# A change to a kernel

A Trainium2 kernel in Tile for eight cores. Each change is traced through the code before it is run; then its result is given, and at the end why.

## The inputs

From the reference program:

~~~python
kernel_name = 'mk_decoder_postln_d1_seqx_r4_bb1e98'
~~~

The reference program's inputs, by name, type and shape, before any split over the cores:

~~~text
x: bfloat16 [4, 1024, 256]
ctx_1024: bfloat16 [4, 77, 256]
L0_attn_Wq: bfloat16 [256, 256]
L0_attn_bq: bfloat16 [256]
L0_attn_Wk: bfloat16 [256, 256]
L0_attn_bk: bfloat16 [256]
L0_attn_Wv: bfloat16 [256, 256]
L0_attn_bv: bfloat16 [256]
L0_attn_Wo: bfloat16 [256, 256]
L0_attn_bo: bfloat16 [256]
L0_attn_layerscale: bfloat16 [256]
L0_xattn_wq_w: bfloat16 [256, 256]
L0_xattn_wq_b: bfloat16 [256]
L0_xattn_wk_w: bfloat16 [256, 256]
L0_xattn_wk_b: bfloat16 [256]
L0_xattn_wv_w: bfloat16 [256, 256]
L0_xattn_wv_b: bfloat16 [256]
L0_xattn_dense_w: bfloat16 [256, 256]
L0_xattn_dense_b: bfloat16 [256]
L0_ffn_W_r: bfloat16 [256, 256]
L0_ffn_W_k: bfloat16 [256, 256]
L0_ffn_W_v: bfloat16 [256, 256]
L0_ffn_mu_r: bfloat16 [256]
L0_ffn_mu_k: bfloat16 [256]
~~~

## The kernel

This version passes the check below.

~~~python
import math
import ml_dtypes
import numpy as np
import concourse.bass as bass
import concourse.tile as tile
from concourse import mybir
from concourse.kernels.custom_comms.operand import DstId, remote_transfer
from concourse.libnrt import PhysicalAddress, get_dma_mask_from_physical, logical_to_physical_core_id
BF = mybir.dt.bfloat16
F32 = mybir.dt.float32
I32 = mybir.dt.int32
AF = mybir.ActivationFunctionType
OP = mybir.AluOpType
ET = mybir.EngineType
AX = mybir.AxisListType.X
VECS = ["L0_attn_bq", "L0_attn_bk", "L0_attn_bv", "L0_attn_bo", "L0_attn_layerscale",
        "L0_xattn_wq_b", "L0_xattn_wk_b", "L0_xattn_wv_b", "L0_xattn_dense_b",
        "L0_ffn_mu_r", "L0_ffn_mu_k"]
MATS = ["L0_attn_Wk", "L0_attn_Wo", "L0_attn_Wv", "L0_attn_Wq",
        "L0_xattn_wk_w", "L0_xattn_wv_w", "L0_xattn_wq_w", "L0_xattn_dense_w",
        "L0_ffn_W_r", "L0_ffn_W_k", "L0_ffn_W_v"]
NK = 77
CH = 128
NCH = 5
ROWS = 8 * NK
HB = [0, 1, 3, 4, 5]
EPS = 1e-5
LOGIT_LIMIT = 76.0
ORDER = None
def input_shard_spec():
    return {"x": (("core_a", "core_b"), None, None),
            "ctx_1024": (("core_a", "core_b"), None, None)}
def _tables():
    bf = ml_dtypes.bfloat16
    ident = np.eye(128, dtype=np.float32)
    hm = np.zeros((128, 8), np.float32)
    for e in range(128):
        hm[e, e // 16] = 1
    rm = np.zeros((128, 2, NCH, 3), np.float32)
    for c in range(NCH):
        for p in range(CH):
            r = c * CH + p
            if r < ROWS:
                rm[p, :, c, r // NK - HB[c]] = 1
    tab = np.concatenate([ident, hm, rm.reshape(128, -1)], 1).astype(bf)
    sel = np.zeros((8, 8), np.float32)
    for r in range(1, 8, 2):
        sel[r, r - 1] = 1
    hind = np.zeros((32, 2, NCH * CH), np.float32)
    for h in range(16):
        hind[h, h // 8, (h % 8) * NK:(h % 8 + 1) * NK] = 1
        hind[16 + h] = hind[h]
    return tab, sel.astype(bf), hind.reshape(32, -1).astype(bf)
class Program:
    def __init__(self):
        self.steps = []
    def add(self, kind, fn):
        self.steps.append((kind, fn))
    def engine(self, kind, eng):
        prog = self
        class Recorder:
            def __getattr__(self, name):
                def call(*a, **k):
                    prog.add(kind, lambda: getattr(eng, name)(*a, **k))
                return call
        return Recorder()
    def issue(self, order):
        for i in order or range(len(self.steps)):
            self.steps[i][1]()
def kernel(tc: tile.TileContext, ins: dict, outs: list) -> None:
    nc = tc.nc
    x, ctxd, out = ins["x"], ins["ctx_1024"], outs[0]
    tab_np, sel_np, hind_np = _tables()
    tab_d = nc.inline_tensor(tab_np, name="ktab")
    sel_d = nc.inline_tensor(sel_np, name="ksel")
    hind_d = nc.inline_tensor(hind_np, name="khind")
    NT = tab_np.shape[1]
    prog = Program()
    V, S, G_ = prog.engine("V", nc.vector), prog.engine("S", nc.scalar), prog.engine("G", nc.gpsimd)
    SP = prog.engine("SP", nc.sync)
    mmr = nc.tensor.matmul
    with tc.sbuf_pool(name="sb", bufs=1) as sb, tc.psum_pool(name="ps", bufs=1) as pp:
        banks = [pp.tile([128, 512], F32, name=f"bank{i}") for i in range(8)]
        uniq = [0]
        def T(shape, dt=BF, name="t"):
            uniq[0] += 1
            return sb.tile(shape, dt, name=f"{name}_{uniq[0]}")
        def pe(*mms):
            def go():
                for o, l, r, st, sp in mms:
                    mmr(o, l, r, start=st, stop=sp)
            prog.add("P", go)
        halfp = nc.tensor.partition_id() % 2
        ones = T([128, 512], BF, "ones")
        V.memset(ones[:], 1.0)
        lnS = T([128, 1], F32, "lnS")
        V.memset(lnS[:], -math.log(1024.0))
        warm = T([128, 1], F32, "warm")
        S.activation(warm[:], lnS[:], AF.Sigmoid)
        mhalf = T([128, 8], F32, "mhalf")
        V.memset(mhalf[:], -0.5)
        tab = T([128, NT], BF, "tab")
        xn = T([128, 8, 256], BF, "xn")
        xv = x[0].rearrange("(i p) d -> p i d", p=128)
        W = {m: T([128, 2, 256], BF, m) for m in MATS}
        rowsA = T([5, 256], BF, "rowsA")
        rowsB = T([len(VECS) - 5, 256], BF, "rowsB")
        ctxn = T([NK, 256], BF, "ctxn")
        selt = T([128, 8], BF, "selt")
        hind = T([32, 2 * NCH * CH], BF, "hind")
        def loadw(eng, m):
            eng.dma_start(out=W[m][:], in_=ins[m][:, :].rearrange("(c p) d -> p c d", p=128))
        SP.dma_start(out=xn[:, 0:4, :], in_=xv[:, 0:4, :])
        S.dma_start(out=tab[:], in_=tab_d[:, :])
        SP.dma_start(out=xn[:, 4:8, :], in_=xv[:, 4:8, :])
        loadw(S, "L0_attn_Wk")
        SP.dma_start(out=rowsA[1:2, :], in_=ins["L0_attn_bk"][:].unsqueeze(0))
        SP.dma_start(out=rowsA[4:5, :], in_=ins["L0_attn_layerscale"][:].unsqueeze(0))
        loadw(S, "L0_attn_Wq")
        loadw(SP, "L0_attn_Wo")
        loadw(SP, "L0_attn_Wv")
        SP.dma_start(out=ctxn[:], in_=ctxd[0])
        for m in MATS[4:]:
            loadw(SP, m)
        for i, n in enumerate(VECS):
            if n in ("L0_attn_bk", "L0_attn_layerscale"):
                continue
            dst = rowsA[i:i + 1, :] if i < 5 else rowsB[i - 5:i - 4, :]
            G_.dma_start(out=dst, in_=ins[n][:].unsqueeze(0))
        def tables():
            pid = nc.sync.partition_id()
            nc.sync.dma_start(out=selt[:], in_=sel_d[bass.ds(pid, 1), :].partition_broadcast(128))
            nc.sync.dma_start(out=hind[:], in_=hind_d[:, :])
        prog.add("SP", tables)
        ident = tab[:, 0:128]
        hmask = tab[:, 128:136]
        rmask = tab[:, 136:136 + 30]
        def filler(n=1, w=512):
            for _ in range(n):
                pe((banks[7][:, 0:w], ones[:, 0:128], ones[:, 0:w], True, True))
        filler(4)
        cen = T([128, 2, 256], BF, "cen")
        V.memset(cen[:], -1.0 / 256)
        for c in range(2):
            V.tensor_scalar_add(cen[:, c, c * 128:(c + 1) * 128], ident, -1.0 / 256)
        def tmat(src, rhs, k):
            p = banks[k]
            pe(*[(p[:, dc * 256:(dc + 1) * 256], src[:, ec, dc * 128:(dc + 1) * 128], rhs[:, ec, :], ec == 0, ec == 1)
                 for dc in range(2) for ec in range(2)])
            return p
        def tplain(src, k):
            p = banks[k]
            pe(*[(p[:, dc * 256 + ec * 128:dc * 256 + ec * 128 + 128], src[:, ec, dc * 128:(dc + 1) * 128], ident,
                  True, True) for dc in range(2) for ec in range(2)])
            return p
        def wtile(name):
            return T([128, 2, 256], BF, name)
        def f2(t):
            return t[:].rearrange("p c e -> p (c e)")
        xT = T([128, 2, 1024], BF, "xT")
        WkT, WqT = wtile("WkT"), wtile("WqT")
        for b in range(2):
            for dc in range(2):
                p = banks[b * 2 + dc]
                pe(*[(p[:, i * 128:(i + 1) * 128], xn[:, b * 4 + i, dc * 128:(dc + 1) * 128], ident, True, True)
                     for i in range(4)])
                (V.tensor_copy if dc == 0 else S.copy)(xT[:, dc, b * 512:(b + 1) * 512], p[:])
            if b == 0:
                filler(1, 384)
                S.copy(f2(WkT), tmat(W["L0_attn_Wk"], cen, 4)[:])
        cols = T([128, 2, 16], F32, "cols")
        colb = T([128, 2, 16], BF, "colb")
        def mkcols(rows, lo, n, bank):
            cp = banks[bank]
            pe(*[(cp[:, dc * 16:dc * 16 + n], rows[:, dc * 128:dc * 128 + 128], ident[0:n, 0:n], True, True)
                 for dc in range(2)])
            V.tensor_copy(cols[:, :, lo:lo + n], cp[:, 0:32].rearrange("p (c n) -> p c n", c=2)[:, :, 0:n])
            V.tensor_copy(colb[:, :, lo:lo + n], cols[:, :, lo:lo + n])
        mkcols(rowsA, 0, 5, 6)
        bp = banks[6][:, 32:34]
        pe(*[(bp[:, ec:ec + 1], cen[:, c, ec * 128:(ec + 1) * 128], colb[:, c, 1:2], c == 0, c == 1)
             for ec in range(2) for c in range(2)])
        bkc = T([128, 2], F32, "bkc")
        V.tensor_copy(bkc[:], bp[:, 0:2])
        D = wtile("Dm")
        for c in range(2):
            V.tensor_scalar_mul(D[:, c, :], cen[:, c, :], cols[:, c, 4:5])
        WoD, WvoT = wtile("WoD"), wtile("WvoT")
        S.copy(f2(WqT), tmat(W["L0_attn_Wq"], cen, 5)[:])
        S.copy(f2(WoD), tmat(W["L0_attn_Wo"], D, 4)[:])
        kc = T([128, 2, 1024], BF, "kc")
        ksq = T([128, 2, 1024], BF, "ksq")
        def keys(b):
            for ec in range(2):
                p = banks[b * 2 + ec]
                pe(*[(p[:], WkT[:, dc, ec * 128:(ec + 1) * 128], xT[:, dc, b * 512:(b + 1) * 512], dc == 0, dc == 1)
                     for dc in range(2)])
                kk = kc[:, ec, b * 512:(b + 1) * 512]
                if ec == 0:
                    V.tensor_scalar_add(kk, p[:], bkc[:, ec:ec + 1])
                else:
                    S.activation(kk, p[:], AF.Identity, bias=bkc[:, ec:ec + 1])
                V.tensor_tensor(ksq[:, ec, b * 512:(b + 1) * 512], kk, kk, OP.mult)
        keys(0)
        def rsqrt(var, n):
            t = T([128, n], F32, "ve")
            G_.tensor_scalar_add(t[:], var[:], EPS)
            r = T([128, n], F32, "rs")
            G_.tensor_tensor(r[:], t[:], mhalf[:, 0:n], OP.pow)
            return r
        def norm_tile(yb, dsts, evac, bank, off=0):
            var = T([128, 1], F32, "var")
            S.activation(T([128, 256], BF, "junk")[:], yb, AF.Square, scale=1.0 / 16, accum_out=var[:])
            r = rsqrt(var, 1)
            dg = T([128, 128], BF, "dg")
            V.tensor_scalar_mul(dg[:], ident, r[:])
            o = banks[bank][:, off:off + 256]
            pe(*[(o[:, c * 128:(c + 1) * 128], yb[:, c * 128:(c + 1) * 128], dg[:], True, True) for c in range(2)])
            evac(dsts, o[:, 0:256].rearrange("p (c t) -> p c t", c=2))
            return r
        def xq(dc, t):
            return xT[:, dc, bass.ds(halfp * 512 + t * 128, 128)]
        qT = T([128, 2, 512], BF, "qT")
        def query(g, ev, bank, bank2):
            p = banks[bank]
            for j in range(2):
                o = p[:, j * 256:(j + 1) * 256]
                pe(*[(o, xq(dc, g * 2 + j), WqT[:, dc, :], dc == 0, False) for dc in range(2)],
                   *[(o, colb[:, c, 0:1].to_broadcast([128, 128]), cen[:, c, :], False, c == 1) for c in range(2)])
            yb = T([128, 2, 256], BF, "qb")
            ev(yb[:].rearrange("p j e -> p (j e)"), p[:])
            var = T([128, 2], F32, "qvar")
            for j in range(2):
                S.activation(T([128, 256], BF, "junk")[:], yb[:, j, :], AF.Square, scale=1.0 / 16, accum_out=var[:, j:j + 1])
            r = rsqrt(var, 2)
            o = banks[bank2]
            for j in range(2):
                dg = T([128, 128], BF, "dg")
                V.tensor_scalar_mul(dg[:], ident, r[:, j:j + 1])
                pe(*[(o[:, c * 256 + j * 128:c * 256 + (j + 1) * 128], yb[:, j, c * 128:(c + 1) * 128], dg[:], True, True)
                     for c in range(2)])
            ev(qT[:, :, g * 256:(g + 1) * 256], o[:].rearrange("p (c t) -> p c t", c=2))
        query(1, S.copy, 5, 7)
        keys(1)
        V.tensor_copy(f2(WvoT), tmat(W["L0_attn_Wv"], WoD, 4)[:])
        rk = T([128, 8], F32, "rk")
        rk0 = T([128, 8], F32, "rk0")
        for b in range(2):
            rp = banks[6][:, 64 + b * 32:96 + b * 32]
            pe(*[(rp[:, i:i + 1], ksq[:, ec, (b * 4 + i) * 128:(b * 4 + i) * 128 + 128], ones[:, 0:1], ec == 0, ec == 1)
                 for i in range(4) for ec in range(2)])
            V.tensor_scalar_add(rk0[:, b * 4:b * 4 + 4], rp[:, 0:4], 256 * EPS)
            G_.tensor_tensor(rk[:, b * 4:b * 4 + 4], rk0[:, b * 4:b * 4 + 4], mhalf[:, 0:4], OP.pow)
        bp = banks[4]
        pe(*[(bp[:, 0:256], colb[:, c, 2:3].to_broadcast([128, 128]), WoD[:, c, :], c == 0, c == 1) for c in range(2)])
        pe(*[(bp[:, 256:512], colb[:, c, 3:4].to_broadcast([128, 128]), D[:, c, :], c == 0, c == 1) for c in range(2)])
        bvoo = T([128, 512], F32, "bvoo")
        V.tensor_copy(bvoo[:], bp[:])
        bvo, boo = bvoo[:, 0:256], bvoo[:, 256:512]
        v2 = T([128, 8, 256], BF, "v2")
        for i in range(0, 8, 2):
            p = banks[i // 2]
            for u in range(2):
                pe(*[(p[:, u * 256:(u + 1) * 256], xT[:, dc, (i + u) * 128:(i + u + 1) * 128], WvoT[:, dc, :],
                      dc == 0, dc == 1) for dc in range(2)])
            V.tensor_tensor(v2[:, i:i + 2, :], p[:].rearrange("p (u e) -> p u e", u=2),
                            bvo.unsqueeze(1).to_broadcast([128, 2, 256]), OP.add)
        x1T = T([128, 2, 512], BF, "x1T")
        y1, r1, y2, r2, aos = [None] * 4, [None] * 4, [None] * 4, [None] * 4, [None] * 4
        def attention(g):
            at = T([128, 8, 256], BF, "at")
            acc = banks[4 if g else 7]
            for i in range(0, 8, 2):
                p = banks[(0, 1, 6)[i // 2 % 3]]
                for u in range(2):
                    pe(*[(p[:, u * 256:u * 256 + 256], kc[:, ec, (i + u) * 128:(i + u + 1) * 128],
                          qT[:, ec, g * 256:(g + 1) * 256], ec == 0, ec == 1) for ec in range(2)])
                for u in range(2):
                    S.activation(at[:, i + u, :], p[:, u * 256:u * 256 + 256], AF.Sigmoid, bias=lnS[:],
                                 scale=rk[:, i + u:i + u + 1])
                if i == 0:
                    pe(*[(acc[:, j * 256:j * 256 + 256], xq(dc, g * 2 + j), cen[:, dc, :], j + dc == 0, False)
                         for j in range(2) for dc in range(2)])
                for u in range(2):
                    pe(*[(acc[:, j * 256:j * 256 + 256], at[:, i + u, j * 128:(j + 1) * 128], v2[:, i + u, :],
                          False, i + u == 7 and j == 1) for j in range(2)])
            for j in range(2):
                t = g * 2 + j
                y1[t] = T([128, 256], BF, "y1b")
                V.tensor_tensor(y1[t][:], acc[:, j * 256:j * 256 + 256], boo, OP.add)
                r1[t] = norm_tile(y1[t][:], x1T[:, :, t * 128:(t + 1) * 128], V.tensor_copy, 5, j * 256)
        query(0, V.tensor_copy, 5, 7)
        attention(1)
        mkcols(rowsB, 5, 6, 2)
        wkT, wvT, wqT = wtile("wkT"), wtile("wvT"), wtile("wqT")
        V.tensor_copy(f2(wkT), tplain(W["L0_xattn_wk_w"], 3)[:])
        ctxT = T([128, 2, 3, NK], BF, "ctxT")
        p = banks[2]
        pe(*[(p[:, c * 128:c * 128 + NK], ctxn[:, c * 128:(c + 1) * 128], ident[0:NK, 0:NK], True, True)
             for c in range(2)])
        for c in range(2):
            V.tensor_copy(ctxT[:, c, :, :], p[:, c * 128:c * 128 + NK].unsqueeze(1).to_broadcast([128, 3, NK]))
        V.tensor_copy(f2(wqT), tplain(W["L0_xattn_wq_w"], 3)[:])
        p = banks[2]
        pe(*[(p[:, ec * 128:ec * 128 + NK], wkT[:, c, ec * 128:(ec + 1) * 128], ctxT[:, c, 0, :], c == 0, c == 1)
             for ec in range(2) for c in range(2)])
        kT = T([128, 2, NK], BF, "kT")
        Kbd = T([128, 2, NCH * CH], BF, "Kbd")
        G_.memset(Kbd[:, :, ROWS:], 0.0)
        for ec in range(2):
            V.tensor_scalar_add(kT[:, ec, :], p[:, ec * 128:ec * 128 + NK], cols[:, ec, 6:7])
            G_.tensor_tensor(Kbd[:, ec, 0:ROWS].rearrange("p (h k) -> p h k", h=8),
                             kT[:, ec, :].unsqueeze(1).to_broadcast([128, 8, NK]),
                             hmask.unsqueeze(2).to_broadcast([128, 8, NK]), OP.mult)
        q2 = [None, None]
        def xquery(g):
            p = banks[4 if g else 5]
            for hf in range(2):
                pe(*[(p[:, hf * 256:(hf + 1) * 256], wqT[:, dc, hf * 128:(hf + 1) * 128],
                      x1T[:, dc, g * 256:(g + 1) * 256], dc == 0, dc == 1) for dc in range(2)])
            q2[g] = T([128, 2, 256], BF, "q2")
            for hf in range(2):
                V.tensor_scalar_add(q2[g][:, hf, :], p[:, hf * 256:(hf + 1) * 256], cols[:, hf, 5:6])
        p = banks[3]
        pe(*[(p[:, hf * 128:(hf + 1) * 128], wqT[:, c, hf * 128:(hf + 1) * 128], wqT[:, c, hf * 128:(hf + 1) * 128],
              c == 0, c == 1) for hf in range(2) for c in range(2)])
        gram = T([128, 2, 128], BF, "gram")
        for hf in range(2):
            V.tensor_tensor(gram[:, hf, :].rearrange("p (h e) -> p h e", h=8),
                            p[:, hf * 128:(hf + 1) * 128].rearrange("p (h e) -> p h e", h=8),
                            hmask.unsqueeze(2).to_broadcast([128, 8, 16]), OP.mult)
        p = banks[2]
        pe(*[(p[:, hf * 128:hf * 128 + NK], gram[:, hf, :], kT[:, hf, :], True, True) for hf in range(2)])
        kk2 = T([128, 2, 2, NK], BF, "kk2")
        for hf in range(2):
            V.tensor_tensor(kk2[:, hf, 0, :], kT[:, hf, :], p[:, hf * 128:hf * 128 + NK], OP.mult)
            V.tensor_scalar_mul(kk2[:, hf, 1, :], kT[:, hf, :], cols[:, hf, 5:6])
        p = banks[3]
        pe(*[(p[0:8, hf * 256:hf * 256 + 2 * NK], hmask, kk2[:, hf].rearrange("p a k -> p (a k)"), True, True)
             for hf in range(2)])
        pg = p[0:8, :].rearrange("p (f n) -> p f n", f=2)
        n2, cb = pg[:, :, 0:NK], pg[:, :, NK:2 * NK]
        ca = T([8, 2, NK], F32, "ca")
        V.tensor_scalar(ca[:], cb, 1.01, None, OP.mult)
        cn = T([8, 2, NK], F32, "cn")
        V.tensor_scalar(cn[:], ca[:], -1.0, None, OP.mult)
        V.tensor_tensor(ca[:], ca[:], cn[:], OP.max)
        room = T([8, 2, NK], F32, "room")
        V.tensor_scalar(room[:], ca[:], -1.0, 4.0 * LOGIT_LIMIT, OP.mult, OP.add)
        V.tensor_scalar(room[:], room[:], 0.0, None, OP.max)
        V.tensor_tensor(room[:], room[:], room[:], OP.mult)
        over = T([8, 2, NK], F32, "over")
        V.scalar_tensor_tensor(over[:], n2, 264.0, room[:], OP.mult, OP.is_gt)
        ocnt = T([8, 1], F32, "ocnt")
        V.tensor_reduce(ocnt[:], over[:], mybir.AxisListType.XY, OP.max)
        ocb = T([8, 1], BF, "ocb")
        V.tensor_copy(ocb[:], ocnt[:])
        p = banks[2]
        pe((p[0:1, 0:1], ocb[:], ones[0:8, 0:1], True, True))
        flag = T([1, 1], I32, "flag")
        V.tensor_copy(flag[:], p[0:1, 0:1])
        bad = []
        prog.add("L", lambda: bad.append(nc.values_load(flag[0:1, 0:1], engines=[ET.PE, ET.Activation, ET.DVE],
                                                        min_val=0, max_val=8)))
        attention(0)
        xquery(1)
        x2T = T([128, 2, 513], BF, "x2T")
        hsend = T([128, 2], BF, "hsend")
        hall = T([128, 8, 2], BF, "hall")
        P = [T([CH, 10, 256], BF, "P") for _ in range(2)]
        def probs(g):
            for c2 in range(5):
                p = banks[(0, 1, 6, 0, 1)[c2]]
                for u in range(2):
                    hf, cc = divmod(c2 * 2 + u, NCH)
                    pe((p[:, u * 256:(u + 1) * 256], Kbd[:, hf, cc * CH:(cc + 1) * CH], q2[g][:, hf, :], True, True))
                S.activation(P[g][:, c2 * 2:c2 * 2 + 2, :].rearrange("p a b -> p (a b)"), p[:], AF.Exp, scale=0.25)
        negm = T([128, 2, 32], BF, "negm")
        mx = T([128, 16], F32, "mx")
        mrest = T([128, 16], F32, "mrest")
        nmT = T([32, 256], BF, "nmT")
        def true_max(g):
            with tc.If(bad[0] > 0):
                b0, b1 = banks[0], banks[1]
                for j in range(2):
                    for hf in range(2):
                        for c in range(2):
                            w = 4 * NK
                            mmr(b0[:, 0:w], q2[g][:, hf, j * 128:(j + 1) * 128], Kbd[:, hf, c * w:(c + 1) * w],
                                start=True, stop=True)
                            nc.vector.tensor_reduce(mx[:, hf * 8 + c * 4:hf * 8 + c * 4 + 4],
                                                    b0[:, 0:w].rearrange("p (h k) -> p h k", h=4), AX, OP.max)
                    nc.vector.tensor_scalar_mul(negm[:, j, 0:16], mx[:], -1.0)
                    nc.vector.tensor_tensor(mrest[:], mx[:], negm[:, j, 0:16], OP.add)
                    nc.vector.tensor_scalar_mul(negm[:, j, 16:32], mrest[:], -1.0)
                    mmr(b1[0:32, j * 128:(j + 1) * 128], negm[:, j, :], ident, start=True, stop=True)
                    nc.vector.tensor_copy(nmT[:, j * 128:(j + 1) * 128], b1[0:32, j * 128:(j + 1) * 128])
                for n in range(2 * NCH):
                    hf, cc = divmod(n, NCH)
                    mmr(b0[:, 0:256], Kbd[:, hf, cc * CH:(cc + 1) * CH], q2[g][:, hf, :], start=True, stop=False)
                    mmr(b0[:, 0:256], hind[:, (hf * NCH + cc) * CH:(hf * NCH + cc + 1) * CH], nmT[:], start=False, stop=True)
                    nc.scalar.activation(P[g][:, n, :], b0[:, 0:256], AF.Exp, scale=0.25)
        probs(1)
        prog.add("I", lambda: true_max(1))
        xquery(0)
        V.tensor_copy(f2(wvT), tplain(W["L0_xattn_wv_w"], 3)[:])
        vp = banks[2]
        for hf in range(2):
            pe(*[(vp[0:CH, (hf * NCH + c) * 48:(hf * NCH + c + 1) * 48],
                  ctxT[:, cc, :, :].rearrange("p a b -> p (a b)")[:, (c * CH) % NK:(c * CH) % NK + CH],
                  wvT[:, cc, hf * 128 + HB[c] * 16:hf * 128 + HB[c] * 16 + 48], cc == 0, cc == 1)
                 for c in range(NCH) for cc in range(2)])
        VW = T([CH, 10, 3, 17], BF, "VW")
        V.tensor_tensor(VW[:, :, :, 0:16].rearrange("p a b j -> p (a b) j"),
                        vp[0:CH, 0:480].rearrange("p (a j) -> p a j", j=16),
                        rmask.unsqueeze(2).to_broadcast([CH, 30, 16]), OP.mult)
        G_.tensor_copy(VW[:, :, :, 16:17].rearrange("p a b j -> p (a b) j"), rmask.unsqueeze(2))
        VW0 = T([CH, 2, 8, 17], BF, "VW0")
        G_.memset(VW0[:], 0.0)
        for hf in range(2):
            G_.tensor_copy(VW0[:, hf, 0:3, :], VW[:, hf * NCH, :, :])
        dT = wtile("dT")
        S.copy(f2(dT), tmat(W["L0_xattn_dense_w"], cen, 3)[:])
        p = banks[2]
        pe(*[(p[0:1, 0:256], colb[:, c, 8:9], cen[:, c, :], c == 0, False) for c in range(2)],
           *[(p[0:1, 0:256], colb[:, c, 7:8], dT[:, c, :], False, c == 1) for c in range(2)])
        drow = T([128, 256], BF, "drow")
        G_.memset(drow[:], 0.0)
        S.copy(drow[0:1, :], p[0:1, 0:256])
        def weighted(t):
            g, j = divmod(t, 2)
            p = banks[2 + j]
            for hf in range(2):
                mms = []
                for c in range(NCH):
                    l = P[g][:, hf * NCH + c, j * 128:(j + 1) * 128]
                    if c == 0:
                        mms.append((p[:, hf * 136:hf * 136 + 136], l, VW0[:, hf].rearrange("p a b -> p (a b)"), True, False))
                    else:
                        mms.append((p[:, hf * 136 + HB[c] * 17:hf * 136 + HB[c] * 17 + 51], l,
                                    VW[:, hf * NCH + c].rearrange("p a b -> p (a b)"), False, c == NCH - 1))
                pe(*mms)
            pv = p[:, 0:272].rearrange("p (h e) -> p h e", e=17)
            rd = T([128, 16], F32, "rd")
            V.reciprocal(rd[:], pv[:, :, 16])
            ao = T([128, 256], BF, "ao")
            V.tensor_tensor(ao[:].rearrange("p (h e) -> p h e", e=16), pv[:, :, 0:16],
                            rd[:].unsqueeze(2).to_broadcast([128, 16, 16]), OP.mult)
            aos[t] = ao
        weighted(3)
        weighted(2)
        probs(0)
        prog.add("I", lambda: true_max(0))
        omu = T([128, 2, 2], F32, "omu")
        V.tensor_scalar(omu[:], cols[:, :, 9:11], -1.0, 1.0, OP.mult, OP.add)
        WrA, WrB, WfA, WfB = wtile("WrA"), wtile("WrB"), wtile("WfA"), wtile("WfB")
        for src, a, b, vi in (("L0_ffn_W_k", WfA, WfB, 1), ("L0_ffn_W_r", WrA, WrB, 0)):
            p = tplain(W[src], 4)
            for c in range(2):
                S.mul(a[:, c, :], p[:, c * 256:(c + 1) * 256], cols[:, c, 9 + vi:10 + vi])
                V.tensor_scalar_mul(b[:, c, :], p[:, c * 256:(c + 1) * 256], omu[:, c, vi:vi + 1])
        WfV = wtile("WfV")
        S.mul(f2(WfV), tplain(W["L0_ffn_W_v"], 4)[:], 0.5)
        def dense(t, b0):
            ao = aos[t]
            p = banks[b0]
            aoT = T([128, 256], BF, "aoT")
            pe(*[(p[:, c * 128:(c + 1) * 128], ao[:, c * 128:(c + 1) * 128], ident, True, True) for c in range(2)])
            S.copy(aoT[:], p[:, 0:256])
            filler()
            pe(*[(p[:, 256:512], aoT[:, c * 128:(c + 1) * 128], dT[:, c, :], c == 0, False) for c in range(2)],
               (p[:, 256:512], ones[:, 0:128], drow[:], False, True))
            y2[t] = T([128, 256], BF, "y2b")
            V.scalar_tensor_tensor(y2[t][:], y1[t][:], r1[t][:], p[:, 256:512], OP.mult, OP.add)
            filler()
            r2[t] = norm_tile(y2[t][:], x2T[:, :, 1 + t * 128:1 + (t + 1) * 128], V.tensor_copy, b0)
        mine = T([128, 4, 256], BF, "mine")
        every = T([128, 8, 4, 256], BF, "every")
        def ffn(t, b0, b1):
            o1 = 1 + t * 128
            pk = banks[b0]
            AB = ((0, o1), (1, o1 - 1))
            for ec in range(2):
                pe(*[(pk[:, ec * 128:(ec + 1) * 128], (WfA, WfB)[s][:, dc, ec * 128:(ec + 1) * 128], x2T[:, dc, o:o + 128],
                      s + dc == 0, s + dc == 2) for s, o in AB for dc in range(2)])
            kr = T([128, 256], BF, "kr")
            S.activation(kr[:], pk[:, 0:256], AF.Relu)
            ka = T([128, 256], BF, "ka")
            V.tensor_tensor(ka[:], kr[:], kr[:], OP.mult)
            pr = banks[b1]
            pe(*[(pr[:, 0:256], x2T[:, dc, o:o + 128], (WrA, WrB)[s][:, dc, :], s + dc == 0, s + dc == 2)
                 for s, o in AB for dc in range(2)])
            th = T([128, 256], F32, "th")
            S.activation(th[:], pr[:, 0:256], AF.Tanh, scale=0.5)
            pv = pk[:, 256:512]
            pe(*[(pv[:, 0:256], ka[:, dc * 128:(dc + 1) * 128], WfV[:, dc, :], dc == 0, dc == 1) for dc in range(2)])
            u = T([128, 256], F32, "u")
            V.scalar_tensor_tensor(u[:], th[:], 1.0, pv[:, 0:256], OP.add, OP.mult)
            y3 = T([128, 256], F32, "y3")
            ssum = T([128, 1], F32, "ssum")
            V.scalar_tensor_tensor(y3[:], y2[t][:], r2[t][:], u[:], OP.mult, OP.add, accum_out=ssum[:])
            ssq = T([128, 1], F32, "ssq3")
            S.activation(T([128, 256], BF, "junk")[:], y3[:], AF.Square, scale=1.0 / 16, accum_out=ssq[:])
            mean = T([128, 1], F32, "mean")
            V.tensor_scalar_mul(mean[:], ssum[:], 1.0 / 256)
            msq = T([128, 1], F32, "msq")
            V.scalar_tensor_tensor(msq[:], mean[:], -1.0, mean[:], OP.mult, OP.mult)
            vv = T([128, 1], F32, "vv")
            G_.tensor_scalar(vv[:], ssq[:], msq[:], EPS, OP.add, OP.add)
            r = T([128, 1], F32, "r3")
            G_.tensor_tensor(r[:], vv[:], mhalf[:, 0:1], OP.pow)
            V.tensor_scalar(mine[:, t, :], y3[:], mean[:], r[:], OP.subtract, OP.mult)
        dense(3, 5)
        V.tensor_copy(hsend[:], x2T[:, :, 512])
        cctx = tc.collective(replica_groups=[list(range(8))], shared_outs=[hall[:], every[:]], sems=5)
        cc = cctx.__enter__()
        def send_halo():
            cc.remote_dma_broadcast_einops(hall[:], hsend[:], remote_sem=cc.sems[4], repeat="R p f -> S p R f")
            cc.wait_inc(cc.sems[4], 16, acquire=[hall[:]])
        prog.add("GH", send_halo)
        dense(2, 6)
        weighted(0)
        weighted(1)
        dense(0, 0)
        dense(1, 1)
        hm = T([128, 2, 8], F32, "hm")
        V.tensor_tensor(hm[:], hall[:].rearrange("p r c -> p c r"), selt[:].unsqueeze(1).to_broadcast([128, 2, 8]), OP.mult)
        hr = T([128, 2], F32, "hr")
        V.tensor_reduce(hr[:], hm[:], AX, OP.add)
        V.tensor_copy(x2T[:, :, 0], hr[:])
        outv = out[:, :, :].flatten_outer_dims().rearrange("(r j p) d -> p r j d", r=8, j=4, p=128)
        ffn(3, 4, 5)
        def send_all():
            cc.remote_dma_broadcast_einops(every[:, :, 3, :], mine[:, 3, :], remote_sem=cc.sems[3], repeat="R p f -> S p R f")
            cc.wait_inc(cc.sems[3], 16, acquire=[every[:, :, 3, :]])
        prog.add("GB", send_all)
        def gather_to_rank0(tiles, early=()):
            for arm in tc.SwitchCoreId([ET.Pool, ET.SP], n=256):
                rank = arm.logical % 8
                root = logical_to_physical_core_id(arm.logical - rank, arm.node_id_4 & 1, trn_type="TRN2")
                pa = PhysicalAddress.from_phys(root)
                mask = get_dma_mask_from_physical(arm.pa.phys, root)
                for t in tiles:
                    cc.remote_dma_fused([remote_transfer(
                        dst_ids=[DstId(rid=pa.rid, pnc=pa.pnc)], dma_engine_mask=mask,
                        remote_sem=cc.sems[t].sem, src=mine[:, t, :], dst=every[:, rank, t, :])])
                if rank == 0:
                    total = 0
                    for r in range(8):
                        ph = logical_to_physical_core_id(arm.logical + r, arm.node_id_4 & 1, trn_type="TRN2")
                        total += bin(get_dma_mask_from_physical(ph, root)).count("1")
                    for t in tiles:
                        cc.wait_inc(cc.sems[t], total, acquire=[every[:, :, t, :]])
                    for t in (*early, *tiles):
                        nc.sync.dma_start(out=outv[:, :, t, :], in_=every[:, :, t, :])
        ffn(0, 0, 3)
        ffn(2, 6, 2)
        prog.add("GS", lambda: gather_to_rank0((0, 2), (3,)))
        ffn(1, 1, 5)
        prog.add("GS", lambda: gather_to_rank0((1,)))
        prog.issue(ORDER)
        cctx.__exit__(None, None, None)
~~~

## The check

Each version is built for the chip and then run in the instruction-level simulator with its race detector on. The run must end, and the outputs must be finite and agree with the reference within bounds. A version can fail by a data race, a semaphore race, a deadlock, NaN or inf, wrong values, a read of memory that it has not written, or a refusal by the build. The simulator fills memory that was never written with NaN and refuses most reads of bytes that still belong to an earlier tile. Tile gives a tile its slot at its first write; tiles of one tag take their slots in the order in which the code first writes them, while other ready work may be reordered; a deadlock over slots is found when the kernel is built. The race detector takes semaphore waits and drains, with what follows from them, as order. Queue order serves between TensorE's matmuls and transposes, except in the row-tile case below; on another engine it does not order a compute instruction's write after an earlier compute instruction's read, whatever the distance. It also counts as data races, when nothing orders them, two engines on one PSUM bank and 32-partition quadrant, reads included; two matmuls from different row tiles of one tiling mode into one bank and quadrant; and two Pool instructions in which different Q7 cores both read or both write the same 16 partitions, the cores being counted from each operand's start partition. A wait on an engine's compute instruction covers its earlier compute instructions. Most reads of SBUF or PSUM bytes last written under another tensor's name are refused, padding included.

## Change 1, to the kernel above

~~~diff
--- before.py
+++ after.py
@@ -26,7 +26,27 @@
 HB = [0, 1, 3, 4, 5]
 EPS = 1e-5
 LOGIT_LIMIT = 76.0
-ORDER = None
+ORDER = [
+    4, 5, 6, 7, 8, 9, 10, 11, 12, 13, 14, 15, 16, 17, 18, 19, 20, 21, 22, 23, 24, 25, 26, 27, 28, 29, 30, 1,
+    35, 0, 3, 31, 2, 32, 33, 34, 42, 37, 40, 36, 38, 41, 39, 47, 45, 48, 43, 46, 56, 44, 49, 57, 50, 60, 51,
+    55, 169, 54, 264, 52, 270, 63, 53, 263, 61, 58, 64, 62, 66, 59, 65, 67, 84, 68, 86, 81, 85, 69, 70, 107,
+    87, 82, 88, 92, 93, 83, 95, 71, 96, 94, 72, 78, 108, 73, 79, 74, 98, 99, 75, 80, 101, 76, 109, 102, 77,
+    89, 104, 97, 111, 105, 123, 110, 100, 119, 112, 106, 120, 113, 126, 121, 127, 90, 103, 161, 91, 122, 132,
+    116, 133, 162, 128, 158, 138, 139, 129, 159, 114, 124, 296, 160, 140, 115, 125, 117, 134, 166, 118, 163,
+    130, 135, 131, 164, 141, 136, 137, 165, 142, 167, 168, 143, 170, 208, 144, 174, 171, 195, 151, 145, 196,
+    175, 202, 152, 176, 203, 172, 197, 146, 199, 179, 181, 147, 204, 177, 200, 153, 198, 148, 178, 154, 149,
+    180, 209, 205, 150, 214, 173, 210, 182, 155, 215, 211, 183, 156, 201, 184, 216, 206, 185, 207, 186, 217,
+    157, 212, 213, 187, 188, 234, 189, 218, 219, 190, 235, 191, 220, 192, 258, 236, 221, 227, 238, 222, 239,
+    259, 244, 228, 223, 241, 242, 311, 240, 229, 224, 314, 193, 230, 237, 267, 243, 231, 225, 194, 226, 250,
+    268, 247, 245, 248, 232, 246, 260, 233, 261, 249, 251, 297, 262, 254, 252, 255, 298, 269, 266, 265, 256,
+    325, 299, 271, 328, 257, 345, 300, 348, 357, 301, 253, 283, 284, 272, 273, 285, 280, 281, 274, 276, 275,
+    277, 282, 286, 287, 278, 309, 279, 288, 289, 290, 302, 291, 292, 293, 360, 310, 294, 312, 303, 295, 304,
+    339, 340, 335, 313, 305, 336, 323, 341, 315, 337, 342, 324, 316, 338, 355, 317, 326, 306, 356, 343, 318,
+    358, 327, 344, 319, 329, 346, 359, 307, 320, 330, 361, 331, 347, 308, 321, 332, 322, 349, 362, 333, 363,
+    334, 350, 364, 374, 351, 365, 370, 375, 366, 371, 352, 401, 372, 402, 373, 353, 367, 403, 368, 376, 354,
+    405, 404, 377, 407, 369, 406, 378, 417, 386, 380, 379, 408, 387, 390, 381, 409, 388, 382, 418, 411, 383,
+    412, 389, 421, 419, 384, 391, 392, 422, 420, 385, 393, 410, 423, 394, 413, 424, 414, 395, 396, 397, 425,
+    398, 427, 399, 426, 428, 415, 429, 400, 430, 416, 431, 432]
 def input_shard_spec():
     return {"x": (("core_a", "core_b"), None, None),
             "ctx_1024": (("core_a", "core_b"), None, None)}
@@ -558,5 +578,6 @@
         prog.add("GS", lambda: gather_to_rank0((0, 2), (3,)))
         ffn(1, 1, 5)
         prog.add("GS", lambda: gather_to_rank0((1,)))
-        prog.issue(ORDER)
+        with tc.manual_schedule():
+            prog.issue(ORDER)
         cctx.__exit__(None, None, None)
~~~

### Trace

1. Hunk 1 replaces `ORDER = None` with a list of step indices; `issue` then runs `self.steps[i][1]()` in that order. It touches the issue order of every buffer, of banks 0 to 7 and of the collective steps. No shape, tag or operand changes. Hunk 2 wraps `prog.issue(ORDER)` in `with tc.manual_schedule():`. `cctx.__exit__` stays outside it.

2. Number the steps. `filler(4)` is 31-34, cen 35-37, the xT loop 38-48, `mkcols(rowsA)` 49-51, D 54-55, `keys(0)` 60-65, `query(1)` 66-77, `keys(1)` 78-83, rk 86-91, bvoo 92-94, v2 95-106, `query(0)` 107-118, `attention(1)` 119-157. Cross weights run 158-193, `values_load` is 194, `attention(0)` 195-233, `xquery(1)` 234-237, `probs(1)` 238-252, `true_max(1)` 253, `xquery(0)` 254-257, VW and drow 258-271. `weighted(3)` and `weighted(2)` are 272-279, `probs(0)` 280-294, `true_max(0)` 295, FFN weights 296-308, `dense(3)` 309-320, hsend 321, halo 322, `dense(2)` 323-334, `weighted(0)` and `weighted(1)` 335-342, `dense(0)` and `dense(1)` 343-366, halo select 367-369, `ffn(3)` 370-384, `send_all` 385, `ffn(0)` 386-400, `ffn(2)` 401-415, gather 416, `ffn(1)` 417-431, gather 432. The total is 433. The list's largest index is 432, so the index range fits. Indices that appear out of place (169, 264, 270, 263, 296, 311, 314, 325, 328, 345, 348, 357, 360) do appear once each.

3. Tile derives dependencies from the issue order, so the question is whether a reader is issued before its writer, or a bank's new writer before its old reader. Start: 1, 35, 0, 3, 31, 2. The memset of ones (0) precedes the first filler; lnS (1) precedes warm (2). `37` and `36` follow 35 and precede 43. 40 and 38 fill banks 1 and 0, 41 and 39 read them; 47 and 45 fill banks 3 and 2, 48 and 46 read them. 44 (WkT) comes before 60. Closed.

4. Bank 5 early: 56 writes, 57 reads, 66 and 67 write, 68 reads, 107 and 108 write, 109 reads, 149 writes, 150 reads. Bank 4: 43/44, 58/59, 84/85, 92-93/94, then 123. Bank 6: 49/50, 52/53, 86/87, 89/90, then 132. Each writer comes after the prior reader. Is 84 early? It needs WoD, which 59 writes just before it. Closed.

5. Is 123, the accumulator seed, dangerous when moved ahead of 119? `j + dc == 0` starts only its first matmul and clears bank 4; 94 has read that bank already. The adders follow as 124, 125, 130, 131, 136, 137, 142, 143, with no other bank 4 writer between. The PSUM page of the Trainium skill says another group's `first_mm` in this bank would clear the bits and lose the sums; none is issued. The same test for bank 7: 115, 117 and their reader 118 precede 199; then 200, 201, 206, 207, 212, 213, 218, 219. The first later filler, 311, follows both readers 220 and 227. Closed by that placement.

6. Scores and v2 share banks 0 and 1. Bank 0: 95-96/97, 119-120/121-122, 138-139/140-141, 195-196/197-198, 214-215/216-217, 238-239/240. Bank 1: 98-99/100, 126-127/128-129, 202-203/204-205, 241-242/243. Bank 6: 132-133/134-135, 208-209/210-211, 244-245/246. 208 is issued ahead of 195, but qT of group 0 is complete at 118, earlier. Scales hold: 88 precedes 121; 91 precedes 134. Closed.

7. Bank 3: 104-105/106, 161/162, 166/167, 174/175-176, 182/183 and 189, 258/259, 267/268. Is n2 still live when 258 is issued? `over` (189), the last reader of `n2`, comes before it. Bank 2: 101-102/103, 158/159, 163/164-165, 168/170 and 172, 177/178 and 180, 192/193, 260-261/262, 269/271. 193 stands between 192 and 260; 194 follows 193. Closed.

8. The late Kbd writes: 169 and 171 precede 238; 173 precedes hf 1's first use, 250. q2 hf 0 (236) precedes 238, and hf 1 (237) precedes 250 and 245. Splitting 244 from 245 is safe, as each matmul has its own start and 246 reads after both.

9. `true_max(1)` (253) rewrites P[1] and banks 0 and 1. All of `probs(1)` is issued before it: the last readers are 249 and 252. The next users, 283 and 280, follow. 272, the first use of P[1], follows too. `true_max(0)` (295) comes after 291 and 294 and before 339 and 335; 355 and 343 reuse banks 1 and 0 later. `bad` is filled by 194. No overwrite is lost.

10. VW and drow: 263, 264 and 270 move early. 263 writes only column 16, 262 writes 0:16, and 266/265 come after all three. 270 precedes 271, so row 0 is not zeroed afterwards. drow and dT precede 312. Bank 4: 297/298-301, 302/303-306, 307/308, then 370. Closed.

11. The tail: 374 precedes 370 and reads x2T 384:513; 334 (tile 2) and 320 (tile 3) are already issued. 401 reads from column 256, supplied by 366. 417 reads column 128, supplied by 354; 386 needs column 0, supplied by 369. 405 takes bank 2 after 337 and 338; 390 takes bank 3 after 341 and 342; 421 takes bank 5 after 375. Does each variance see both terms? 379 and 381 precede 382; 410 and 412 precede 413; 395 and 397 precede 398; 426 and 428 precede 429. Closed.

12. Communication: 321 precedes 322, 322 precedes 367; 384 precedes 385; 415 and 400 precede 416; 431 precedes 432. 385 precedes 416, so the early store of tile 3 follows its `wait_inc`. All cores use one list, and sends precede their waits. Every dependency points backwards in one sequence, so in-order queues following it contain no cycle.

13. Races: the DMAs, Pool partitions and tiles are those already present. The language gives Tile the semaphores and serializes same-bank pairs of two engines within one tile; S and V reading bank 4 at 298 and 299 fall under that. How `manual_schedule` treats these dependencies, the If blocks and the collective's ready signals is not printed, and the Trainium skill does not say; nothing in the printed lines shows it dropping them.

14. No certain fault was found. The riskiest new placement is the fillers in bank 7 and the early seed 123; they close by 227 before 311 and by 94 before 123. The remaining risk is the unseen `manual_schedule`. The forecast is a pass.

Verdict before the run: it passes the check (chance of passing: 83 in 100).

### Result

The version passed the check.

## Why change 1 passed

A near version read memory that it had not written, or went out of bounds:

~~~text
concourse.bass_interp.WorkerFailure: Worker process crashed during simulation: 1 (exit code 1)
Worker 1 raised RuntimeError: Attempt to read data for sbuf tensor every_124_233 (id: 129) accessed memory that's uninitialized
~~~

From that version to this one:

~~~diff
--- before.py
+++ after.py
@@ -28,24 +28,24 @@
 LOGIT_LIMIT = 76.0
 ORDER = [
-    4, 5, 6, 7, 8, 9, 10, 11, 12, 13, 14, 15, 16, 17, 18, 19, 20, 21, 22, 23, 24, 25, 26, 27, 28, 29, 30, 3,
-    1, 35, 0, 31, 2, 32, 33, 34, 42, 37, 40, 36, 38, 41, 39, 45, 47, 43, 46, 56, 44, 49, 57, 50, 63, 55, 51,
-    169, 54, 48, 264, 60, 270, 263, 58, 66, 59, 67, 84, 68, 52, 81, 85, 70, 69, 107, 53, 61, 64, 71, 108, 72,
-    82, 92, 65, 95, 75, 93, 73, 62, 96, 98, 94, 86, 99, 97, 74, 76, 78, 77, 87, 100, 104, 88, 119, 79, 120,
-    126, 109, 105, 121, 101, 102, 80, 111, 123, 83, 110, 106, 124, 122, 89, 112, 127, 113, 90, 161, 128, 138,
-    162, 91, 139, 129, 132, 133, 116, 114, 166, 103, 115, 134, 117, 125, 118, 140, 130, 158, 131, 141, 167,
-    136, 199, 135, 159, 296, 160, 163, 195, 164, 196, 137, 165, 197, 142, 143, 198, 202, 144, 203, 174, 151,
-    145, 208, 175, 168, 204, 146, 209, 176, 147, 170, 200, 205, 179, 214, 172, 171, 210, 148, 177, 181, 215,
-    152, 178, 149, 201, 180, 216, 150, 182, 153, 206, 211, 154, 183, 207, 184, 217, 212, 173, 155, 213, 185,
-    156, 186, 218, 187, 219, 157, 188, 234, 220, 235, 189, 221, 227, 258, 236, 222, 228, 311, 223, 190, 314,
-    259, 241, 229, 238, 239, 244, 230, 242, 224, 240, 267, 191, 237, 243, 231, 225, 192, 247, 248, 226, 268,
-    245, 250, 193, 251, 246, 232, 260, 233, 261, 249, 297, 262, 254, 252, 255, 325, 298, 265, 256, 269, 266,
-    299, 328, 257, 345, 300, 348, 271, 357, 301, 360, 194, 302, 253, 280, 303, 281, 283, 272, 282, 304, 273,
-    284, 286, 274, 287, 285, 289, 275, 290, 288, 309, 276, 292, 310, 293, 277, 291, 312, 278, 294, 279, 313,
-    305, 295, 306, 315, 335, 336, 339, 316, 340, 337, 323, 317, 338, 307, 324, 341, 343, 308, 318, 326, 342,
-    344, 319, 355, 327, 346, 356, 320, 329, 358, 347, 330, 331, 349, 359, 321, 350, 361, 332, 322, 351, 333,
-    334, 362, 352, 363, 374, 364, 353, 375, 365, 354, 370, 371, 366, 367, 372, 368, 417, 401, 373, 418, 369,
-    402, 419, 386, 403, 387, 405, 404, 388, 420, 407, 389, 406, 390, 408, 392, 391, 409, 376, 421, 393, 410,
-    411, 423, 412, 394, 422, 413, 396, 414, 395, 424, 397, 425, 398, 427, 399, 426, 428, 415, 429, 400, 430,
-    377, 378, 416, 431, 379, 380, 381, 432, 382, 383, 384, 385]
+    4, 5, 6, 7, 8, 9, 10, 11, 12, 13, 14, 15, 16, 17, 18, 19, 20, 21, 22, 23, 24, 25, 26, 27, 28, 29, 30, 1,
+    35, 0, 3, 31, 2, 32, 33, 34, 42, 37, 40, 36, 38, 41, 39, 47, 45, 48, 43, 46, 56, 44, 49, 57, 50, 60, 51,
+    55, 169, 54, 264, 52, 270, 63, 53, 263, 61, 58, 64, 62, 66, 59, 65, 67, 84, 68, 86, 81, 85, 69, 70, 107,
+    87, 82, 88, 92, 93, 83, 95, 71, 96, 94, 72, 78, 108, 73, 79, 74, 98, 99, 75, 80, 101, 76, 109, 102, 77,
+    89, 104, 97, 111, 105, 123, 110, 100, 119, 112, 106, 120, 113, 126, 121, 127, 90, 103, 161, 91, 122, 132,
+    116, 133, 162, 128, 158, 138, 139, 129, 159, 114, 124, 296, 160, 140, 115, 125, 117, 134, 166, 118, 163,
+    130, 135, 131, 164, 141, 136, 137, 165, 142, 167, 168, 143, 170, 208, 144, 174, 171, 195, 151, 145, 196,
+    175, 202, 152, 176, 203, 172, 197, 146, 199, 179, 181, 147, 204, 177, 200, 153, 198, 148, 178, 154, 149,
+    180, 209, 205, 150, 214, 173, 210, 182, 155, 215, 211, 183, 156, 201, 184, 216, 206, 185, 207, 186, 217,
+    157, 212, 213, 187, 188, 234, 189, 218, 219, 190, 235, 191, 220, 192, 258, 236, 221, 227, 238, 222, 239,
+    259, 244, 228, 223, 241, 242, 311, 240, 229, 224, 314, 193, 230, 237, 267, 243, 231, 225, 194, 226, 250,
+    268, 247, 245, 248, 232, 246, 260, 233, 261, 249, 251, 297, 262, 254, 252, 255, 298, 269, 266, 265, 256,
+    325, 299, 271, 328, 257, 345, 300, 348, 357, 301, 253, 283, 284, 272, 273, 285, 280, 281, 274, 276, 275,
+    277, 282, 286, 287, 278, 309, 279, 288, 289, 290, 302, 291, 292, 293, 360, 310, 294, 312, 303, 295, 304,
+    339, 340, 335, 313, 305, 336, 323, 341, 315, 337, 342, 324, 316, 338, 355, 317, 326, 306, 356, 343, 318,
+    358, 327, 344, 319, 329, 346, 359, 307, 320, 330, 361, 331, 347, 308, 321, 332, 322, 349, 362, 333, 363,
+    334, 350, 364, 374, 351, 365, 370, 375, 366, 371, 352, 401, 372, 402, 373, 353, 367, 403, 368, 376, 354,
+    405, 404, 377, 407, 369, 406, 378, 417, 386, 380, 379, 408, 387, 390, 381, 409, 388, 382, 418, 411, 383,
+    412, 389, 421, 419, 384, 391, 392, 422, 420, 385, 393, 410, 423, 394, 413, 424, 414, 395, 396, 397, 425,
+    398, 427, 399, 426, 428, 415, 429, 400, 430, 416, 431, 432]
 def input_shard_spec():
     return {"x": (("core_a", "core_b"), None, None),
~~~

The tightest place is the early store of tile 3. `gather_to_rank0((0, 2), (3,))` is step 416, and on rank 0 it copies `every[:, :, 3, :]` to `outv`. It announces only `cc.sems[0]` and `cc.sems[2]`, with `acquire=` over tiles 0 and 2. Tile 3 is filled and announced only in `send_all`, step 385, through `cc.wait_inc(cc.sems[3], 16, acquire=[every[:, :, 3, :]])`.

That call holds no engine. It makes this core's later reads and writes of the acquired buffer wait for the count, so 385 must be issued before 416. The rule comes from the settled behaviour of `wait_inc`, together with the code. The passing list has 385 just after `422, 420` and 416 near its end, as `430, 416, 431, 432`.

The near list ends `430, 377, 378, 416, 431, 379, 380, 381, 432, 382, 383, 384, 385`. There the tile 3 store is issued before 384 has written `mine[:, 3, :]` and before `send_all` has sent or announced tile 3, so no count guards the read. The message names `every_124_233` as uninitialized; the message gives no instruction, but the only reads of `every` in the code are the stores in `gather_to_rank0`, and of these only the tile 3 store inside 416 has no earlier `wait_inc` that acquires its tile. In the kernel before the change, `range(len(self.steps))` kept 385 ahead of 416.

The trace in hindsight. Step 12 decided it: "385 precedes 416, so the early store of tile 3 follows its `wait_inc`" is the condition the near version lacks. 

The recounted step numbers and the bank sequences of steps 3 to 11 agree with the code. Step 14 ranked the fillers and the early seed 123 as riskiest; the near run points to the early store instead.

Step 13 left the handling inside `manual_schedule` open, as its lines are not printed. The pass settles that doubt for this order in the simulator only; a chip was not run.

To carry over. When a hand-written issue order moves collective steps, check for each read of a received buffer that the step with the `wait_inc` acquiring it is issued earlier, especially where one step stores a tile whose count another step announces.
